# A change to a kernel

A Trainium2 kernel in raw Bass. Each change is traced through the code before it is run; then its result is given, and at the end why.

## The inputs

From the reference program:

~~~python
kernel_name = 'mk_cond_resid_d2_seqx_r2_8d22db'
~~~

The reference program's inputs, by name, type and shape:

~~~text
x: float32 [64, 128, 2048]
cond_128: float32 [64, 128]
fside_S_0: float32 [128]
L0_cond_weight: float32 [128, 32, 9]
L0_cond_c_weight: float32 [128, 128]
L1_cond_W0: float32 [128, 128]
L1_cond_b0: float32 [128]
L1_cond_W1: float32 [128, 128]
L1_cond_b1: float32 [128]
L1_cond_W2: float32 [128, 8]
L1_cond_b2: float32 [8]
L1_cond_weight: float32 [8, 128, 128, 1]
L1_cond_bias_k: float32 [8, 128]
~~~

## The kernel

This version passes the check below. Lines that stand in the diff are not repeated here, as marked.

~~~python
from contextlib import ExitStack
import concourse.bass as bass
from concourse import mybir
F32 = mybir.dt.float32
F32R = mybir.dt.float32r
ALU = mybir.AluOpType
ACT = mybir.ActivationFunctionType
AX = mybir.AxisListType
P = 128
PH = 4
U = 4
# ... lines 12 to 18 stand in the diff
def number(sample):
    n, k = sample
    return n * U + k
def done(sample, each=1, lag=0):
    n, k = sample
    return n * (U * each) + (k + 1 + lag) * each
def buf(sample):
    return sample[1] % 2
def uses(sample):
    n, k = sample
    return n * (U // 2) + k // 2
def at_least(eng, sem, value):
    if isinstance(value, int) and value <= 0:
        return
    eng.wait_ge(sem, value)
def cond_resid_kernel(nc, x, cond, bias, conv_w, ctx_w, w0, b0, w1, b1, w2, b2, mix_w, mix_b, out):
    NS, C, T = x.shape
    CG, K = conv_w.shape[1:]
    G = C // CG
    NK = mix_b.shape[0]
    N = T // PH
    M = K + PH - 1
    ROUNDS = NS // U
    PC = NK + 1
    CONV, MIX = 3 * M, 3 * G
    STEPS = CONV + MIX
    assert C == P and CG == Q and G == PH and N == 512 and K == 2 * PH + 1 and NS % U == 0
    assert NK * NS == 512 and LAG * (G - 1) < MIX + 1
    with ExitStack() as stack:
        def sb(name, shape, dt=F32):
            return stack.enter_context(nc.sbuf_tensor(name, shape, dt))
        def sem(name):
            return stack.enter_context(nc.semaphore(name))
        def two(make, name, *args):
            return [make(f"{name}{k}", *args) for k in range(2)]
        x_in = two(sb, "x_in", [P, T])
        x_ph = two(sb, "x_ph", [P, PH, N])
        x_hi = two(sb, "x_hi", [P, PH, N + 2], F32R)
        x_lo = two(sb, "x_lo", [P, PH, N + 2], F32R)
        def x_inner(tile):
            return tile[:, :, 1:N + 1]
        def x_halo(tile):
# ... lines 61 to 68 stand in the diff
        mix_sum_f = sb("mix_sum_f", [P, P])
        mix_f = sb("mix_f", [P, P])
        mix_parts = two(sb, "mix_parts", [P, 2, P], F32R)
        mix_rep = two(sb, "mix_rep", [P, G, 2, P], F32R)
        mix_dram = [nc.dram_tensor(f"mix_dram{k}", [P, 2, P], F32, kind="Internal").ap() for k in range(2)]
# ... lines 74 to 81 stand in the diff
        cond_nat = sb("cond_nat", [NS, P])
        cond_t = sb("cond_t", [P, NS])
        ctxw_t = sb("ctxw_t", [P, P])
        w0_sb = sb("w0_sb", [P, P])
        w1_sb = sb("w1_sb", [P, P])
        w2_sb = sb("w2_sb", [P, NK])
# ... lines 88 to 100 stand in the diff
        total = sb("total", [NS, 1])
# ... lines 102 to 125 stand in the diff
        cond_turned = sem("cond_turned")
        cond_copied = sem("cond_copied")
        mixw_turned = sem("mixw_turned")
        mixw_copied = sem("mixw_copied")
        mlp_mm = sem("mlp_mm")
        mlp_act = sem("mlp_act")
        soft = sem("soft")
        ctx_mm = sem("ctx_mm")
        ctx_made = sem("ctx_made")
        ctx_mix_mm = sem("ctx_mix_mm")
        att_mm = sem("att_mm")
# ... lines 137 to 148 stand in the diff
        mix_made = sem("mix_made")
        mix_stored = two(sem, "mix_stored")
# ... lines 151 to 156 stand in the diff
            return not isinstance(n, int) or 0 <= n < ROUNDS
        def is_sample(s, b):
# ... lines 159 to 171 stand in the diff
            def ahead(*values):
                for v in values:
                    if not isinstance(v, int):
                        sp.compute_val(v)
                return values
            def load(s):
                if not exists(s):
                    return
                b, taken = ahead(number(s), done(s, lag=-2))
                at_least(sp, x_split_ph, taken)
                sp.dma_start(x_in[buf(s)][:, :], x[b, :, :]).then_inc(x_loaded[buf(s)], DMA)
            def store_mix(s):
                if not exists(s):
                    return
                b = buf(s)
                made, taken = ahead(done(s), DMA * G * uses(s))
                sp.wait_ge(mix_made, made)
                at_least(sp, mix_loaded[b], taken)
                sp.dma_start(mix_dram[b][:, :, :], mix_parts[b][:, :, :].bitcast(F32)).then_inc(mix_stored[b], DMA)
            def load_mix(s):
                if not exists(s):
                    return
                b = buf(s)
                stored, mixed = ahead(DMA * (uses(s) + 1), done(s, PH, lag=-2))
                sp.wait_ge(mix_stored[b], stored)
                at_least(sp, z_ready, mixed)
                for r in range(PH):
# ... lines 199 to 292 stand in the diff
            def mix_step(s, r, i):
                if not exists(s):
                    return
# ... lines 296 to 334 stand in the diff
                if not exists(s):
                    return
                act.wait_ge(x_loaded[buf(s)], DMA * (uses(s) + 1))
# ... lines 338 to 383 stand in the diff
                if not exists(s):
                    return
                dve.wait_ge(x_split_ph, done(s))
                at_least(dve, y_ready, done(s, G, lag=-2))
                nc.vector.tensor_copy(x_inner(x_hi[buf(s)]), x_ph[buf(s)][:, :, :]).then_inc(x_hi_made, 1)
            def rest_x(s):
                if not exists(s):
                    return
                dve.wait_ge(x_hi_made, done(s))
                nc.vector.tensor_tensor(x_inner(x_lo[buf(s)]), x_ph[buf(s)][:, :, :],
                                        x_inner(x_hi[buf(s)]).bitcast(F32), ALU.subtract).then_inc(x_lo_made, 1)
            def rest_y(s, g):
                if not exists(s):
# ... lines 397 to 488 stand in the diff
                                            par[s[1]][:, ks].unsqueeze(2).broadcast_to([P, NK // 2, P]),
                                            ALU.mult).then_inc(prod_made, 1)
                pool.wait_ge(prod_made, done(s, 2))
                for n, half in enumerate((4, 2)):
                    nc.gpsimd.tensor_tensor(mix_prod[:, 0:half, :], mix_prod[:, 0:half, :],
                                            mix_prod[:, half:2 * half, :], ALU.add).then_inc(mix_sum, 1)
                    pool.wait_ge(mix_sum, done(s, 3, lag=-1) + n + 1)
                nc.gpsimd.tensor_tensor(mix_sum_f[:, :], mix_prod[:, 0, :], mix_prod[:, 1, :],
                                        ALU.add).then_inc(mix_sum, 1)
                pool.wait_ge(mix_sum, done(s, 3))
                nc.gpsimd.tensor_tensor(mix_f[:, :], mix_sum_f[:, :], ident[:, :], ALU.add)
                at_least(pool, mix_stored[buf(s)], DMA * uses(s))
                nc.gpsimd.tensor_tensor(mix_parts[buf(s)][:, 0, :], mix_sum_f[:, :], ident[:, :],
                                        ALU.add).then_inc(mix_hi_made, 1)
                pool.wait_ge(mix_hi_made, done(s))
                nc.gpsimd.tensor_tensor(mix_parts[buf(s)][:, 1, :], mix_f[:, :],
# ... lines 505 to 511 stand in the diff
        "L1_cond_W1", "L1_cond_b1", "L1_cond_W2", "L1_cond_b2", "L1_cond_weight", "L1_cond_bias_k"]
def kernel(**inputs):
    import numpy as np
    import concourse.bacc as bacc
    from concourse.bass_utils import run_bass_kernel_spmd
    nc = bacc.Bacc("TRN2", target_bir_lowering=False, num_devices=1)
    arrays, args = {}, []
    for name in _INS:
        a = np.ascontiguousarray(inputs[name])
        arrays[f"in_{name}_dram"] = a
        args.append(nc.dram_tensor(f"in_{name}_dram", a.shape, mybir.dt.from_np(a.dtype), kind="ExternalInput").ap())
    shape = inputs["x"].shape
    args.append(nc.dram_tensor("out_dram", shape, F32, kind="ExternalOutput").ap())
    cond_resid_kernel(nc, *args)
    r = run_bass_kernel_spmd(nc, [arrays], core_ids=[0])
    return r.results[0]["out_dram"]
~~~

## The check

Each version is built for the chip and then run in the instruction-level simulator with its race detector on. The run must end, and the outputs must be finite and agree with the reference within bounds. A version can fail by a data race, a semaphore race, a deadlock, NaN or inf, wrong values, a read of memory that it has not written, or a refusal by the build. The simulator fills memory that was never written with NaN and refuses most reads of bytes that still belong to an earlier tile. The race detector takes semaphore waits and drains, with what follows from them, as order. Queue order serves between TensorE's matmuls and transposes, except in the row-tile case below; on another engine it does not order a compute instruction's write after an earlier compute instruction's read, whatever the distance. It also counts as data races, when nothing orders them, two engines on one PSUM bank and 32-partition quadrant, reads included; two matmuls from different row tiles of one tiling mode into one bank and quadrant; and two Pool instructions in which different Q7 cores both read or both write the same 16 partitions, the cores being counted from each operand's start partition. A wait on an engine's compute instruction covers its earlier compute instructions. Most reads of SBUF or PSUM bytes last written under another tensor's name are refused, padding included.

## Change 1, to the kernel above

~~~diff
--- before.py
+++ after.py
@@ -12,7 +12,9 @@
 Q = 32
 DMA = 16
 AHEAD = 4
-LAG = 4
+LAG = 2
+MIX_LATE = 2
+OFFSETS = (0, 1, 4, 5, 8, 9, 2, 3, 6, 7, 10, 11)
 def after(sample, lag):
     n, k = sample
     return n + (k + lag) // U, (k + lag) % U
@@ -61,8 +63,8 @@
             return tile[:, :, 0:N + 2:N + 1]
         def x_at(tile, rows, m):
             return tile[rows, m % PH, m // PH:m // PH + N]
-        y_hi = two(sb, "y_hi", [P, G, N], F32R)
-        y_lo = two(sb, "y_lo", [P, G, N], F32R)
+        y_hi = [sb(f"y_hi{k}", [P, G, N], F32R) for k in range(U)]
+        y_lo = [sb(f"y_lo{k}", [P, G, N], F32R) for k in range(U)]
         z_out = two(sb, "z_out", [P, T])
         par = [sb(f"par{k}", [P, PC]) for k in range(U)]
         mix_prod = sb("mix_prod", [P, NK, P])
@@ -74,8 +76,6 @@
         cw_hi = sb("cw_hi", [P, M, P], F32R)
         cw_lo = sb("cw_lo", [P, M, P], F32R)
         cw_nat = sb("cw_nat", [P, CG, K])
-        cw_rep = sb("cw_rep", [P, K, G, CG])
-        wt_f = sb("wt_f", [P, K, Q])
         wt_hi = sb("wt_hi", [P, K, Q], F32R)
         wt_lo = sb("wt_lo", [P, K, Q], F32R)
         ctxw_nat = sb("ctxw_nat", [P, P])
@@ -88,13 +88,13 @@
         b2_sb = sb("b2_sb", [1, NK])
         cols = sb("cols", [P, 3])
         mixb_sb = sb("mixb_sb", [NK, P])
-        mixw_nat = sb("mixw_nat", [P, NK, P])
+        mixw_nat = z_out[0][:, 0:NK * P].rearrange("o (k i) -> o k i", k=NK)
         mixw_t = sb("mixw_t", [P, NK, P])
         h1 = sb("h1", [P, NS])
         h2 = sb("h2", [P, NS])
         ident = sb("ident", [P, P])
         ones = sb("ones", [NS, P])
-        logit = sb("logit", [NS, NK])
+        spare = sb("spare", [1, 2])
         top = sb("top", [NS, 1])
         ntop = sb("ntop", [NS, 1])
         expd = sb("expd", [NS, NK])
@@ -102,24 +102,24 @@
         inv = sb("inv", [NS, 1])
         att = sb("att", [NS, NK])
         mixb_t = sb("mixb_t", [P, NK])
-        aggb_prod = sb("aggb_prod", [P, NS, NK])
-        att_diag = sb("att_diag", [NS, NS, NK])
+        aggb_prod = z_out[1][:, 0:NS * NK].rearrange("p (s k) -> p s k", k=NK)
+        att_diag = z_out[1][0:NS, 1024:1024 + NS * NK].rearrange("p (s k) -> p s k", k=NK)
         ctx_c = sb("ctx_c", [P, NS])
         agg_b = sb("agg_b", [P, NS])
         table = sb("table", [P, NS, PC])
         ps = stack.enter_context(nc.psum_tensor("ps", [P, 8, 512], F32))
         y_ps = ps[:, 0:G, :]
         z_ps = ps[:, G:G + PH, :]
-        wt_ps = ps[:, 0:3, :].rearrange("p b (k o) -> p (b k) o", k=4)
-        weights_loaded = sem("weights_loaded")
+        wt_ps = ps[:, 0, 0:K * Q].rearrange("p (k o) -> p k o", k=K)
+        cond_loaded = sem("cond_loaded")
+        mlp_loaded = sem("mlp_loaded")
+        mixw_loaded = sem("mixw_loaded")
         conv_w_loaded = sem("conv_w_loaded")
         ident_made = sem("ident_made")
         consts_made = sem("consts_made")
         cw_cleared = sem("cw_cleared")
         halos_cleared = sem("halos_cleared")
-        taps_spread = sem("taps_spread")
         taps_turned = sem("taps_turned")
-        wt_copied = sem("wt_copied")
         wt_split = sem("wt_split")
         cw_hi_placed = sem("cw_hi_placed")
         cw_lo_placed = sem("cw_lo_placed")
@@ -137,12 +137,15 @@
         table_made = sem("table_made")
         x_loaded = two(sem, "x_loaded")
         x_split_ph = sem("x_split_ph")
+        x_first_split = sem("x_first_split")
+        x_first_half = sem("x_first_half")
         x_hi_made = sem("x_hi_made")
         x_lo_made = sem("x_lo_made")
         y_ready = sem("y_ready")
         y_hi_made = sem("y_hi_made")
         y_lo_made = sem("y_lo_made")
         par_made = sem("par_made")
+        par_first = sem("par_first")
         prod_made = sem("prod_made")
         mix_sum = sem("mix_sum")
         mix_hi_made = sem("mix_hi_made")
@@ -151,6 +154,7 @@
         mix_loaded = two(sem, "mix_loaded")
         z_ready = sem("z_ready")
         z_read = sem("z_read")
+        z_last_read = sem("z_last_read")
         z_stored = two(sem, "z_stored")
         def exists(sample):
             n, _ = sample
@@ -159,13 +163,17 @@
             return isinstance(s[0], int) and number(s) == b
         def pipeline(eng, slot):
             last = ROUNDS - 1
-            for k in range(U):
-                slot((0, k))
-            with eng.Fori(1, last) as n:
+            for s in range(2 * U):
+                slot((s // U, s % U))
+            with eng.Fori(2, last) as n:
                 for k in range(U):
                     slot((n, k))
-            for s in range(U * last, NS + 2):
+            for s in range(U * last, NS + 3):
                 slot((s // U, s % U))
+        def y_at(s):
+            return z_ps if is_sample(s, 1) else y_ps
+        def z_at(s):
+            return y_ps if is_sample(s, NS - 2) else z_ps
         block = stack.enter_context(nc.Block())
         @block.sync
         def _(sp):
@@ -199,94 +207,92 @@
                     sp.dma_start(mix_rep[b][Q * r:Q * r + Q, :, :, :].bitcast(F32).rearrange("c g h o -> c g (h o)"),
                                  mix_dram[b].rearrange("(g c) h o -> c g (h o)", g=G)).then_inc(mix_loaded[b], DMA)
             def store(s):
-                if not exists(s):
+                if not exists(s) or is_sample(s, NS - 1):
                     return
                 b, read = ahead(number(s), done(s, 2))
                 sp.wait_ge(z_read, read)
                 sp.dma_start(out[b, :, :], z_out[buf(s)][:, :]).then_inc(z_stored[buf(s)], DMA)
             sp.dma_start(cw_nat[:, :, :], conv_w[:, :, :]).then_inc(conv_w_loaded, DMA)
             load((0, 0))
-            for to, of in (
-                (cond_nat[:, :], cond[:, :]),
-                (ctxw_nat[:, :], ctx_w[:, :]),
-                (w0_sb[:, :], w0[:, :]),
-                (cols[:, 0:1], bias.rearrange("(c a) -> c a", a=1)),
-                (cols[:, 1:2], b0.rearrange("(c a) -> c a", a=1)),
-                (cols[:, 2:3], b1.rearrange("(c a) -> c a", a=1)),
-                (mixb_sb[:, :], mix_b[:, :]),
-                (w1_sb[:, :], w1[:, :]),
-                (w2_sb[:, :], w2[:, :]),
-                (b2_sb[:, :], b2.rearrange("(a k) -> a k", a=1)),
-                (mixw_nat[:, :, :], mix_w.rearrange("k o i a -> o k (i a)")),
-            ):
-                sp.dma_start(to, of).then_inc(weights_loaded, DMA)
+            sp.dma_start(mixw_nat[:, :, :], mix_w.rearrange("k o i a -> o k (i a)")).then_inc(mixw_loaded, DMA)
             load((0, 1))
             load((0, 2))
             load((0, 3))
             def slot(s):
+                load_mix(after(s, -1))
+                store(after(s, -3))
                 load(after(s, AHEAD))
                 store_mix(s)
-                store(after(s, -2))
-                load_mix(s)
             pipeline(sp, slot)
+            for h in range(2):
+                sp.wait_ge(z_last_read, 2 * h + 2)
+                sp.dma_start(out[NS - 1, :, h * (T // 2):(h + 1) * (T // 2)],
+                             z_out[(NS - 1) % 2][:, h * (T // 2):(h + 1) * (T // 2)]).then_inc(z_stored[(NS - 1) % 2], DMA)
             sp.wait_ge(z_stored[0], DMA * (NS // 2))
-            sp.wait_ge(z_stored[1], DMA * (NS // 2))
+            sp.wait_ge(z_stored[1], DMA * (NS // 2 + 1))
         @block.tensor
         def _(pe):
             pe.wait_ge(ident_made, 2)
-            pe.wait_ge(taps_spread, 1)
+            pe.wait_ge(conv_w_loaded, DMA)
             for k in range(K):
-                mm = pe.matmul(ps[:, k // 4, k % 4 * P:k % 4 * P + P],
-                               cw_rep[:, k, :, :].rearrange("o q c -> o (q c)"), ident[:, :],
-                               start=True, stop=k != K // 2)
+                for g in range(G):
+                    rows = slice(Q * g, Q * g + Q)
+                    mm = pe.matmul(wt_ps[rows, k, :], cw_nat[rows, :, k], ident[rows, rows],
+                                   start=True, stop=k != K // 2)
                 if k == K // 2:
-                    mm = pe.matmul(ps[:, k // 4, k % 4 * P:k % 4 * P + P], ident[:, :], ident[:, :],
-                                   start=False, stop=True)
+                    for g in range(G):
+                        rows = slice(Q * g, Q * g + Q)
+                        mm = pe.matmul(wt_ps[rows, k, :], ident[rows, rows], ident[rows, rows],
+                                       start=False, stop=True)
             mm.then_inc(taps_turned, 1)
-            def turn_cond():
-                pe.wait_ge(weights_loaded, DMA * 11)
-                pe.transpose(ps[:, 4, 0:NS], cond_nat[:, :], ident[0:NS, 0:NS])
-                pe.transpose(ps[:, 4, 3 * P:3 * P + NK], mixb_sb[:, :], ident[0:NK, 0:NK])
-                pe.transpose(ps[:, 4, P:2 * P], ctxw_nat[:, :], ident[:, :]).then_inc(cond_turned, 1)
-            def first_layer():
-                pe.wait_ge(cond_copied, 3)
-                pe.matmul(ps[:, 5, 0:NS], w0_sb[:, :], cond_t[:, :], start=True, stop=True).then_inc(mlp_mm, 1)
-                pe.matmul(ps[:, 4, 0:NS], ctxw_t[:, :], cond_t[:, :], start=True, stop=True).then_inc(ctx_mm, 1)
-            def turn_mixw():
-                for k in range(NK):
-                    mm = pe.transpose(ps[:, 6 + k // 4, k % 4 * P:k % 4 * P + P], mixw_nat[:, k, :], ident[:, :])
-                mm.then_inc(mixw_turned, 1)
-            def second_layer():
-                pe.wait_ge(mlp_act, 1)
-                pe.matmul(ps[:, 5, 0:NS], w1_sb[:, :], h1[:, :], start=True, stop=True).then_inc(mlp_mm, 1)
+            def keep_warm(times):
+                for _ in range(times):
+                    pe.matmul(ps[:, 3, 0:P], ident[:, :], ident[:, :], start=True, stop=True)
             def third_layer():
                 pe.wait_ge(mlp_act, 2)
                 pe.wait_ge(consts_made, 1)
                 pe.matmul(ps[0:NS, 5, 0:NK], h2[:, :], w2_sb[:, :], start=True, stop=False)
                 pe.matmul(ps[0:NS, 5, 0:NK], ones[0:1, 0:NS], b2_sb[:, :], start=False, stop=True).then_inc(mlp_mm, 1)
+            def attention():
+                pe.wait_ge(soft, 6)
+                pe.wait_ge(mixw_copied, 1)
+                pe.matmul(ps[:, 7, :], ones[:, :], att_diag.rearrange("p s k -> p (s k)"),
+                          start=True, stop=True).then_inc(att_mm, 1)
+            def context():
+                pe.wait_ge(cond_copied, 3)
+                pe.matmul(ps[:, 4, 0:NS], ctxw_t[:, :], cond_t[:, :], start=True, stop=True).then_inc(ctx_mm, 1)
             def context_mixed():
-                pe.wait_ge(mixw_copied, 1)
                 pe.wait_ge(ctx_made, 1)
                 for k in range(NK):
                     mm = pe.matmul(ps[:, 6, k * NS:(k + 1) * NS], mixw_t[:, k, :], ctx_c[:, :], start=True, stop=True)
                 mm.then_inc(ctx_mix_mm, 1)
-            def attention():
-                pe.wait_ge(soft, 7)
-                pe.matmul(ps[:, 7, :], ones[:, :], att_diag[:, :, :].rearrange("p s k -> p (s k)"),
-                          start=True, stop=True).then_inc(att_mm, 1)
-            between = {4: (turn_cond,), 10: (first_layer, turn_mixw), 20: (second_layer,), 28: (third_layer,),
-                       32: (context_mixed,), 44: (attention,)}
+            between = {4: third_layer, 20: context, 23: attention, 29: context_mixed}
             def conv_step(s, g, i):
                 if not exists(s):
                     return
                 rows = slice(Q * g, Q * g + Q)
                 if i == 0:
                     if g == 0:
-                        pe.wait_ge(x_lo_made, done(s))
-                    at_least(pe, y_lo_made, done(s, G, lag=-2) + g + 1)
-                m, term = i // 3, i % 3
-                w, xx = ((cw_hi, x_hi), (cw_lo, x_hi), (cw_hi, x_lo))[term]
-                mm = pe.matmul(y_ps[:, g, :], w[rows, m, :], x_at(xx[buf(s)], rows, m),
+                        if is_sample(s, 0):
+                            pe.wait_ge(x_first_half, 1)
+                        else:
+                            pe.wait_ge(x_hi_made, done(s))
+                    if is_sample(s, 1):
+                        if g == 0:
+                            pe.wait_ge(table_made, 2)
+                    elif is_sample(s, 2):
+                        pe.wait_ge(y_lo_made, g + 1)
+                    elif not is_sample(s, 0):
+                        pe.wait_ge(y_lo_made, done(s, G, lag=-2) + g + 1)
+                if g == 0 and i == M and is_sample(s, 0):
+                    pe.wait_ge(x_hi_made, 1)
+                if g == 0 and i == 2 * M:
+                    pe.wait_ge(x_lo_made, done(s))
+                if i < 2 * M:
+                    m, w, xx = OFFSETS[i // 2], (cw_hi, cw_lo)[i % 2], x_hi
+                else:
+                    m, w, xx = OFFSETS[i - 2 * M], cw_hi, x_lo
+                mm = pe.matmul(y_at(s)[:, g, :], w[rows, m, :], x_at(xx[buf(s)], rows, m),
                                start=i == 0, stop=i == CONV - 1)
                 if i == CONV - 1:
                     mm.then_inc(y_ready, 1)
@@ -296,39 +302,69 @@
                 rows = slice(Q * r, Q * r + Q)
                 if i == 0:
                     if r == 0:
-                        pe.wait_ge(y_lo_made, done(s, G))
                         pe.wait_ge(mix_loaded[buf(s)], DMA * G * (uses(s) + 1))
-                    at_least(pe, z_read, done(s, 2, lag=-2) + r // 2 + 1)
-                g, term = i // 3, i % 3
-                h, yy = ((0, y_hi), (1, y_hi), (0, y_lo))[term]
-                mm = pe.matmul(z_ps[:, r, :], mix_rep[buf(s)][rows, g, h, :], yy[buf(s)][rows, g, :],
+                    if is_sample(s, 0):
+                        pe.wait_ge(y_lo_made, G + r + 1)
+                    elif is_sample(s, NS - 2):
+                        pe.wait_ge(y_lo_made, G * (NS - 1) + r + 1)
+                    elif is_sample(s, NS - 1):
+                        if r % 2 == 0:
+                            pe.wait_ge(z_read, 2 * (NS - 3) + r // 2 + 1)
+                        if r == 0:
+                            pe.wait_ge(y_lo_made, G * NS)
+                    elif r % 2 == 0:
+                        pe.wait_ge(z_read, done(s, 2, lag=-2) + r // 2 + 1)
+                if i < 2 * G:
+                    g, h, yy = i // 2, i % 2, y_hi
+                else:
+                    g, h, yy = i - 2 * G, 0, y_lo
+                mm = pe.matmul(z_at(s)[:, r, :], mix_rep[buf(s)][rows, g, h, :], yy[s[1]][rows, g, :],
                                start=i == 0, stop=i == MIX - 1)
                 if i == MIX - 1:
                     mm.then_inc(z_ready, 1)
+            def steps(s):
+                if isinstance(s[0], int) and number(s) < MIX_LATE:
+                    return CONV
+                if isinstance(s[0], int) and number(s) >= NS:
+                    return MIX
+                return CONV + MIX
             def step(s, t, i):
-                if i < CONV:
+                if steps(s) == MIX:
+                    mix_step(after(s, -MIX_LATE), t, i)
+                elif i < CONV:
                     conv_step(s, t, i)
                 else:
-                    mix_step(after(s, -1), t, i - CONV)
+                    mix_step(after(s, -MIX_LATE), t, i - CONV)
             def slot(s):
-                for i in range(STEPS):
+                for i in range(steps(s)):
                     if is_sample(s, 0) and i in between:
-                        for part in between[i]:
-                            part()
+                        between[i]()
                     for t in range(PH):
                         if i >= LAG * t:
                             step(s, t, i - LAG * t)
-                        else:
-                            step(after(s, -1), t, i - LAG * t + STEPS)
+                        elif not is_sample(s, 0):
+                            step(after(s, -1), t, i - LAG * t + steps(after(s, -1)))
+            keep_warm(2)
+            pe.wait_ge(cond_loaded, DMA * 3)
+            pe.transpose(ps[:, 4, 0:NS], cond_nat[:, :], ident[0:NS, 0:NS])
+            pe.transpose(ps[:, 4, 3 * P:3 * P + NK], mixb_sb[:, :], ident[0:NK, 0:NK])
+            pe.transpose(ps[:, 4, P:2 * P], ctxw_nat[:, :], ident[:, :]).then_inc(cond_turned, 1)
+            pe.wait_ge(mixw_loaded, DMA)
+            for k in range(NK // 2):
+                pe.transpose(ps[:, 6, k * P:k * P + P], mixw_nat[:, k, :], ident[:, :])
+            pe.wait_ge(mlp_loaded, DMA * 7)
+            pe.wait_ge(cond_copied, 1)
+            pe.matmul(ps[:, 5, 0:NS], w0_sb[:, :], cond_t[:, :], start=True, stop=True).then_inc(mlp_mm, 1)
+            for k in range(NK // 2, NK):
+                mm = pe.transpose(ps[:, 7, (k - NK // 2) * P:(k - NK // 2) * P + P], mixw_nat[:, k, :], ident[:, :])
+            mm.then_inc(mixw_turned, 1)
+            pe.wait_ge(mlp_act, 1)
+            pe.matmul(ps[:, 5, 0:NS], w1_sb[:, :], h1[:, :], start=True, stop=True).then_inc(mlp_mm, 1)
+            keep_warm(4)
             pe.wait_ge(cw_hi_placed, PH)
             pe.wait_ge(cw_lo_placed, PH)
             pe.wait_ge(halos_cleared, 4)
             pipeline(pe, slot)
-        def copy_taps(eng, groups, write):
-            eng.wait_ge(taps_turned, 1)
-            for g in groups:
-                rows = slice(Q * g, Q * g + Q)
-                write(wt_f[rows, :, :], wt_ps[rows, 0:K, Q * g:Q * g + Q]).then_inc(wt_copied, 1)
         @block.scalar
         def _(act):
             def split_phases(s):
@@ -338,46 +374,70 @@
                 at_least(act, x_lo_made, done(s, lag=-2))
                 nc.scalar.activation(x_ph[buf(s)][:, :, :], x_in[buf(s)][:, :].rearrange("c (n q) -> c q n", q=PH),
                                      ACT.Copy).then_inc(x_split_ph, 1)
+            def split_half(h):
+                pair = slice(2 * h, 2 * h + 2)
+                return nc.scalar.activation(x_ph[0][:, pair, :],
+                                            x_in[0][:, :].rearrange("c (n q) -> c q n", q=PH)[:, pair, :], ACT.Copy)
             def round_y(s, g):
                 if not exists(s):
                     return
                 act.wait_ge(y_ready, done(s, G, lag=-1) + g + 1)
                 if g == 0:
-                    at_least(act, z_ready, done(s, PH, lag=-2))
-                nc.scalar.activation(y_hi[buf(s)][:, g, :], y_ps[:, g, :], ACT.Copy).then_inc(y_hi_made, 1)
+                    at_least(act, z_ready, done(s, PH, lag=-U))
+                nc.scalar.activation(y_hi[s[1]][:, g, :], y_at(s)[:, g, :], ACT.Copy).then_inc(y_hi_made, 1)
             def take_z(s, h):
-                if not exists(s):
+                if not exists(s) or is_sample(s, NS - 1):
                     return
                 act.wait_ge(z_ready, done(s, PH, lag=-1) + 2 * h + 2)
                 if h == 0:
                     act.wait_ge(par_made, done(s))
                     at_least(act, z_stored[buf(s)], DMA * uses(s))
                 pair = slice(2 * h, 2 * h + 2)
-                nc.scalar.activation(z_out[buf(s)][:, :].rearrange("c (n q) -> c q n", q=PH)[:, pair, :], z_ps[:, pair, :],
+                nc.scalar.activation(z_out[buf(s)][:, :].rearrange("c (n q) -> c n q", q=PH)[:, :, pair],
+                                     z_at(s)[:, pair, :].rearrange("c q n -> c n q"),
                                      ACT.Identity, bias=par[s[1]][:, NK:NK + 1]).then_inc(z_read, 1)
-            def copy(o, i):
-                return nc.scalar.activation(o, i, ACT.Copy)
-            split_phases((0, 0))
-            copy_taps(act, (2, 3), copy)
-            act.wait_ge(wt_split, 1)
-            act.wait_ge(cw_cleared, 1)
-            for r in range(PH):
-                copy(cw_hi[:, r:r + K, Q * r:Q * r + Q], wt_hi[:, :, :].bitcast(F32)).then_inc(cw_hi_placed, 1)
-            split_phases((0, 1))
-            act.wait_ge(weights_loaded, DMA * 11)
+            for to, of, loaded in (
+                (cond_nat[:, :], cond[:, :], cond_loaded),
+                (ctxw_nat[:, :], ctx_w[:, :], cond_loaded),
+                (mixb_sb[:, :], mix_b[:, :], cond_loaded),
+                (w0_sb[:, :], w0[:, :], mlp_loaded),
+                (cols[:, 1:2], b0.rearrange("(c a) -> c a", a=1), mlp_loaded),
+                (w1_sb[:, :], w1[:, :], mlp_loaded),
+                (cols[:, 2:3], b1.rearrange("(c a) -> c a", a=1), mlp_loaded),
+                (w2_sb[:, :], w2[:, :], mlp_loaded),
+                (b2_sb[:, :], b2.rearrange("(a k) -> a k", a=1), mlp_loaded),
+                (cols[:, 0:1], bias.rearrange("(c a) -> c a", a=1), mlp_loaded),
+            ):
+                act.dma_start(to, of).then_inc(loaded, DMA)
+            act.wait_ge(consts_made, 1)
+            nc.scalar.activation(spare[0:1, 0:1], ones[0:1, 0:1], ACT.Gelu)
+            act.wait_ge(x_loaded[0], DMA)
+            split_half(0).then_inc(x_first_split, 1)
+            act.wait_ge(mlp_loaded, DMA * 7)
             act.wait_ge(mlp_mm, 1)
             nc.scalar.activation(h1[:, :], ps[:, 5, 0:NS], ACT.Gelu, bias=cols[:, 1:2]).then_inc(mlp_act, 1)
+            split_half(1).then_inc(x_split_ph, 1)
             act.wait_ge(mlp_mm, 2)
             nc.scalar.activation(h2[:, :], ps[:, 5, 0:NS], ACT.Gelu, bias=cols[:, 2:3]).then_inc(mlp_act, 1)
-            act.wait_ge(soft, 3)
-            nc.scalar.activation(expd[:, :], logit[:, :], ACT.Exp, bias=ntop[:, 0:1]).then_inc(mlp_act, 1)
+            nc.scalar.activation(spare[0:1, 1:2], ones[0:1, 0:1], ACT.Exp)
+            act.wait_ge(soft, 2)
+            nc.scalar.activation(expd[:, :], ps[0:NS, 5, 0:NK], ACT.Exp, bias=ntop[:, 0:1]).then_inc(mlp_act, 1)
+            split_phases((0, 1))
             def slot(s):
-                take_z(after(s, -2), 0)
-                take_z(after(s, -2), 1)
+                take_z(after(s, -3), 0)
+                take_z(after(s, -3), 1)
                 split_phases(after(s, 2))
                 for g in range(G):
                     round_y(s, g)
             pipeline(act, slot)
+            act.wait_ge(par_made, NS)
+            act.wait_ge(z_stored[(NS - 1) % 2], DMA * (NS // 2 - 1))
+            act.wait_ge(z_ready, PH * (NS - 1) + 2)
+            for h in range(2):
+                n = slice(h * (N // 2), (h + 1) * (N // 2))
+                nc.scalar.activation(z_out[(NS - 1) % 2][:, :].rearrange("c (n q) -> c n q", q=PH)[:, n, 0:2],
+                                     z_ps[:, 0:2, n].rearrange("c q n -> c n q"),
+                                     ACT.Identity, bias=par[U - 1][:, NK:NK + 1]).then_inc(z_last_read, 1)
         @block.vector
         def _(dve):
             def round_x(s):
@@ -397,92 +457,108 @@
                     return
                 dve.wait_ge(y_hi_made, done(s, G, lag=-1) + g + 1)
                 if g == 0:
-                    at_least(dve, z_ready, done(s, PH, lag=-2))
-                nc.vector.tensor_tensor(y_lo[buf(s)][:, g, :], y_ps[:, g, :], y_hi[buf(s)][:, g, :].bitcast(F32),
+                    at_least(dve, z_ready, done(s, PH, lag=-U))
+                nc.vector.tensor_tensor(y_lo[s[1]][:, g, :], y_at(s)[:, g, :], y_hi[s[1]][:, g, :].bitcast(F32),
                                         ALU.subtract).then_inc(y_lo_made, 1)
-            dve.wait_ge(conv_w_loaded, DMA)
-            nc.vector.tensor_copy(cw_rep[:, :, :, :],
-                                  cw_nat[:, :, :].rearrange("o c k -> o k c").unsqueeze(2)
-                                  .broadcast_to([P, K, G, CG])).then_inc(taps_spread, 1)
-            copy_taps(dve, (0, 1), nc.vector.tensor_copy)
-            dve.wait_ge(wt_copied, PH)
-            nc.vector.tensor_copy(wt_hi[:, :, :], wt_f[:, :, :]).then_inc(wt_split, 1)
+            dve.wait_ge(taps_turned, 1)
+            nc.vector.tensor_copy(wt_hi[:, :, :], wt_ps).then_inc(wt_split, 1)
             dve.wait_ge(wt_split, 1)
-            nc.vector.tensor_tensor(wt_lo[:, :, :], wt_f[:, :, :], wt_hi[:, :, :].bitcast(F32),
+            nc.vector.tensor_tensor(wt_lo[:, :, :], wt_ps, wt_hi[:, :, :].bitcast(F32),
                                     ALU.subtract).then_inc(wt_split, 1)
+            dve.wait_ge(cond_turned, 1)
+            nc.vector.tensor_copy(cond_t[:, :], ps[:, 4, 0:NS]).then_inc(cond_copied, 1)
             dve.wait_ge(wt_split, 2)
             dve.wait_ge(cw_cleared, 2)
             for r in range(PH):
                 nc.vector.tensor_copy(cw_lo[:, r:r + K, Q * r:Q * r + Q], wt_lo[:, :, :].bitcast(F32)
                                       ).then_inc(cw_lo_placed, 1)
-            round_x((0, 0))
+            dve.wait_ge(x_first_split, 1)
+            nc.vector.tensor_copy(x_inner(x_hi[0])[:, 0:2, :], x_ph[0][:, 0:2, :]).then_inc(x_first_half, 1)
+            dve.wait_ge(x_split_ph, 1)
+            nc.vector.tensor_copy(x_inner(x_hi[0])[:, 2:4, :], x_ph[0][:, 2:4, :]).then_inc(x_hi_made, 1)
+            dve.wait_ge(mlp_mm, 3)
+            nc.vector.tensor_reduce(top[:, :], ps[0:NS, 5, 0:NK], AX.X, ALU.max).then_inc(soft, 1)
+            dve.wait_ge(soft, 1)
+            nc.vector.tensor_scalar(ntop[:, :], top[:, :], -1.0, None, ALU.mult).then_inc(soft, 1)
+            dve.wait_ge(x_first_half, 1)
             rest_x((0, 0))
-            dve.wait_ge(cond_turned, 1)
-            nc.vector.tensor_copy(cond_t[:, :], ps[:, 4, 0:NS]).then_inc(cond_copied, 1)
+            dve.wait_ge(mlp_act, 3)
+            nc.vector.tensor_reduce(total[:, :], expd[:, :], AX.X, ALU.add).then_inc(soft, 1)
+            dve.wait_ge(soft, 3)
+            nc.vector.reciprocal(inv[:, :], total[:, :]).then_inc(soft, 1)
+            dve.wait_ge(soft, 4)
+            nc.vector.tensor_scalar(att[:, :], expd[:, :], inv[:, 0:1], None, ALU.mult).then_inc(soft, 1)
             nc.vector.tensor_copy(ctxw_t[:, :], ps[:, 4, P:2 * P]).then_inc(cond_copied, 1)
             nc.vector.tensor_copy(mixb_t[:, :], ps[:, 4, 3 * P:3 * P + NK]).then_inc(cond_copied, 1)
-            round_x((0, 1))
-            dve.wait_ge(ctx_mm, 1)
-            nc.vector.tensor_scalar(ctx_c[:, :], ps[:, 4, 0:NS], cols[:, 0:1], None, ALU.add).then_inc(ctx_made, 1)
             dve.wait_ge(mixw_turned, 1)
             nc.vector.tensor_copy(mixw_t[:, :, :].rearrange("i k o -> i (k o)"),
                                   ps[:, 6:8, :].rearrange("i b n -> i (b n)")).then_inc(mixw_copied, 1)
-            dve.wait_ge(mlp_mm, 3)
-            nc.vector.tensor_copy(logit[:, :], ps[0:NS, 5, 0:NK]).then_inc(soft, 1)
-            dve.wait_ge(soft, 1)
-            nc.vector.tensor_reduce(top[:, :], logit[:, :], AX.X, ALU.max).then_inc(soft, 1)
-            dve.wait_ge(soft, 2)
-            nc.vector.tensor_scalar(ntop[:, :], top[:, :], -1.0, None, ALU.mult).then_inc(soft, 1)
-            dve.wait_ge(mlp_act, 3)
-            nc.vector.tensor_reduce(total[:, :], expd[:, :], AX.X, ALU.add).then_inc(soft, 1)
-            dve.wait_ge(soft, 4)
-            nc.vector.reciprocal(inv[:, :], total[:, :]).then_inc(soft, 1)
             dve.wait_ge(soft, 5)
-            nc.vector.tensor_scalar(att[:, :], expd[:, :], inv[:, 0:1], None, ALU.mult).then_inc(soft, 1)
-            dve.wait_ge(soft, 6)
-            nc.vector.tensor_tensor(att_diag[:, :, :], ident[0:NS, 0:NS].unsqueeze(2).broadcast_to([NS, NS, NK]),
+            nc.vector.tensor_tensor(att_diag, ident[0:NS, 0:NS].unsqueeze(2).broadcast_to([NS, NS, NK]),
                                     att[:, :].unsqueeze(1).broadcast_to([NS, NS, NK]), ALU.mult).then_inc(soft, 1)
-            rest_x((0, 1))
+            dve.wait_ge(ctx_mm, 1)
+            nc.vector.tensor_scalar(ctx_c[:, :], ps[:, 4, 0:NS], cols[:, 0:1], None, ALU.add).then_inc(ctx_made, 1)
             dve.wait_ge(att_mm, 1)
             nc.vector.tensor_copy(table[:, :, 0:NK], ps[:, 7, :].rearrange("p (s k) -> p s k", k=NK)
                                   ).then_inc(table_made, 1)
             dve.wait_ge(ctx_mix_mm, 1)
-            nc.vector.tensor_tensor(aggb_prod[:, :, :], ps[:, 6, :].rearrange("p (k s) -> p s k", k=NK),
+            nc.vector.tensor_tensor(aggb_prod, ps[:, 6, :].rearrange("p (k s) -> p s k", k=NK),
                                     mixb_t[:, :].unsqueeze(1).broadcast_to([P, NS, NK]),
                                     ALU.add).then_inc(table_made, 1)
-            dve.wait_ge(table_made, 2)
-            nc.vector.tensor_tensor(aggb_prod[:, :, :], aggb_prod[:, :, :], table[:, :, 0:NK],
-                                    ALU.mult).then_inc(table_made, 1)
-            dve.wait_ge(table_made, 3)
-            nc.vector.tensor_reduce(agg_b[:, :], aggb_prod[:, :, :], AX.X, ALU.add).then_inc(table_made, 1)
-            dve.wait_ge(table_made, 4)
-            nc.vector.tensor_tensor(table[:, :, NK:NK + 1].rearrange("p s a -> p (s a)"), agg_b[:, :],
-                                    ctx_c[:, :], ALU.add).then_inc(table_made, 1)
+            round_x((0, 1))
+            rest_x((0, 1))
+            def finish_table():
+                dve.wait_ge(table_made, 2)
+                nc.vector.tensor_tensor(aggb_prod, aggb_prod, table[:, :, 0:NK], ALU.mult).then_inc(table_made, 1)
+                dve.wait_ge(table_made, 3)
+                nc.vector.tensor_reduce(agg_b[:, :], aggb_prod, AX.X, ALU.add).then_inc(table_made, 1)
+                dve.wait_ge(table_made, 4)
+                nc.vector.tensor_tensor(table[:, :, NK:NK + 1].rearrange("p s a -> p (s a)"), agg_b[:, :],
+                                        ctx_c[:, :], ALU.add).then_inc(table_made, 1)
             def slot(s):
                 if not is_sample(s, 0):
                     round_x(after(s, 1))
                     rest_x(after(s, 1))
                 for g in range(G):
                     rest_y(s, g)
+                if is_sample(s, 0):
+                    finish_table()
             pipeline(dve, slot)
+            dve.wait_ge(par_made, NS)
+            dve.wait_ge(z_stored[(NS - 1) % 2], DMA * (NS // 2 - 1))
+            dve.wait_ge(z_ready, PH * NS)
+            for h in range(2):
+                n = slice(h * (N // 2), (h + 1) * (N // 2))
+                nc.vector.tensor_scalar(z_out[(NS - 1) % 2][:, :].rearrange("c (n q) -> c n q", q=PH)[:, n, 2:4],
+                                        z_ps[:, 2:4, n].rearrange("c q n -> c n q"),
+                                        par[U - 1][:, NK:NK + 1], None, ALU.add).then_inc(z_last_read, 1)
         @block.gpsimd
         def _(pool):
             nc.gpsimd.memset(ident[:, :], 0.0).then_inc(ident_made, 1)
             pool.wait_ge(ident_made, 1)
             nc.gpsimd.affine_select(out=ident[:, :], in_=ident[:, :], compare_op=ALU.not_equal, fill=1.0,
                                     base=0, pattern=[[-1, P]], channel_multiplier=1).then_inc(ident_made, 1)
+            nc.gpsimd.memset(ones[:, :], 1.0).then_inc(consts_made, 1)
             for part in (cw_hi, cw_lo):
                 nc.gpsimd.memset(part[:, :, :].bitcast(F32), 0.0).then_inc(cw_cleared, 1)
             for part in (x_hi, x_lo):
                 for k in range(2):
                     nc.gpsimd.memset(x_halo(part[k]).bitcast(F32), 0.0).then_inc(halos_cleared, 1)
-            nc.gpsimd.memset(ones[:, :], 1.0).then_inc(consts_made, 1)
+            pool.wait_ge(wt_split, 1)
+            pool.wait_ge(cw_cleared, 1)
+            for r in range(PH):
+                nc.gpsimd.tensor_copy(cw_hi[:, r:r + K, Q * r:Q * r + Q], wt_hi[:, :, :].bitcast(F32)
+                                      ).then_inc(cw_hi_placed, 1)
             def mix_matrix(s):
                 if not exists(s):
                     return
                 at_least(pool, z_read, done(s, 2, lag=-U))
-                nc.gpsimd.tensor_copy(par[s[1]][:, :], table[:, number(s), :]).then_inc(par_made, 1)
-                pool.wait_ge(par_made, done(s))
+                if is_sample(s, 0):
+                    nc.gpsimd.tensor_copy(par[0][:, 0:NK], table[:, 0, 0:NK]).then_inc(par_first, 1)
+                    pool.wait_ge(par_first, 1)
+                else:
+                    nc.gpsimd.tensor_copy(par[s[1]][:, :], table[:, number(s), :]).then_inc(par_made, 1)
+                    pool.wait_ge(par_made, done(s))
                 for k in range(0, NK, NK // 2):
                     ks = slice(k, k + NK // 2)
                     nc.gpsimd.tensor_tensor(mix_prod[:, ks, :], mixw_t[:, ks, :],
@@ -505,7 +581,10 @@
                                         mix_parts[buf(s)][:, 0, :].bitcast(F32),
                                         ALU.subtract).then_inc(mix_made, 1)
                 pool.wait_ge(mix_made, done(s))
-            pool.wait_ge(table_made, 5)
+                if is_sample(s, 0):
+                    pool.wait_ge(table_made, 5)
+                    nc.gpsimd.tensor_copy(par[0][:, NK:PC], table[:, 0, NK:PC]).then_inc(par_made, 1)
+            pool.wait_ge(table_made, 1)
             pool.wait_ge(mixw_copied, 1)
             pipeline(pool, mix_matrix)
 _INS = ["x", "cond_128", "fside_S_0", "L0_cond_weight", "L0_cond_c_weight", "L1_cond_W0", "L1_cond_b0",
~~~

### Trace

1. The diff, in order.
- Constants: LAG 4→2, MIX_LATE=2, OFFSETS (12 entries).
- y_hi/y_lo grow to U=4 buffers. cw_rep, wt_f and logit go. mixw_nat becomes a view of z_out[0]; aggb_prod and att_diag become views of z_out[1].
- wt_ps becomes bank 0, columns 0:288. Load semaphores are split; x_first_split, x_first_half, par_first and z_last_read are added.
- pipeline runs 8 head slots, Fori 2..14, then a tail to NS+2. y_at/z_at swap banks 0-3 and 4-7 for samples 1 and NS-2.
- SP: slot is reordered and the last store is split in two.
- PE: tap turning per 32-row tile, keep_warm in bank 3, new `between`, mix two samples late.
- ACT: issues weight DMAs, splits sample 0 in halves, and evacuates half of the last sample.
- DVE: reordered preamble, finish_table, and the other half of the last sample. Pool: places cw_hi and copies par[0] in two parts.

2. Shapes: NS·NK=512 and NK=4+4 in the mix tree, so NK=8 and NS=64. T=2048, N=512, M=12, CONV=36, MIX=12. The assert `LAG*(G-1) < MIX+1` is 6<13. SBUF in bytes per partition: x_in 16384, x_ph 16384, x_hi+x_lo 32896, y 65536, z_out 16384, cw 12288, mix_rep 8192, and roughly 20 KiB more. The sum stays well below 208 KiB.

3. Taps. Are the 32-row matmuls into bank 0 a conflict? Row tile g writes partitions 32g..32g+31 only, so each quadrant has one row tile. At k=4 the `start=False` matmul adds to its own columns, whose bits were set by k=4's start in that quadrant. The next start clears bits and not data. DVE reads after `taps_turned` 1. The first conv write to bank 0 follows `cw_lo_placed` 4, which DVE raises after its wait for wt_split 2.

4. Preamble banks. Bank 4: the transposes are read by three copies, and context() waits cond_copied 3. Bank 5: layer 2 waits mlp_act 1, layer 3 waits mlp_act 2. DVE reads it for top, and ACT's exp waits soft 2, so the two reads are apart. Banks 6 and 7 are rewritten after mixw_copied 1. Soft counts are top 1, ntop 2, total 3, inv 4, att 5, att_diag 6, which match the waits.

5. Loads: cond_loaded has 3 DMAs and mlp_loaded has 7 (w0, b0, w1, b1, w2, b2, bias). Waits are 3·16 and 7·16. DVE reads cols[:,0:1] after ctx_mm, raised by PE after its mlp_loaded wait.

6. Aliases. mixw_nat is last read by PE transposes, and take_z(0) waits z_ready 2. att_diag is read by attention(), also before z_ready. aggb_prod is last read at table_made 4; take_z(1) waits par_made 2, and Pool raises par_made 1 only after table_made 5. The tensor name stays z_out throughout.

7. Sample 0 in halves: OFFSETS[0..5]=0,1,4,5,8,9 have phases 0,1, ready at x_first_half 1. At g=0, i=12 PE waits x_hi_made 1, before every other g reaches 12. At i=24 it waits x_lo_made 1.

8. Bank swaps. Conv 1 in banks 4-7 waits table_made 2, which follows all DVE reads of 4, 6, 7 and, through mlp_act 3, ACT's read of 5. Conv 2 waits y_lo_made g+1. Conv 3 waits 8+g+1, sample 2's group g. Mix 0 waits 4+r+1, sample 1's group r. Middle mix s waits z_read 2(s-1)+r//2+1, sample s-1's half; odd r follows its even neighbour in the PE queue. Mix 62 in banks 0-3 waits 4·63+r+1. Mix 63 in banks 4-7 waits z_read 122+r//2+1, sample 61. Every reuse is covered, and row tile t always writes bank t or 4+t.

9. Does mix s see its own y? Conv s+2 has waited y_lo_made 4(s+1)+1, above 4s+4. For 63 the line `pe.wait_ge(y_lo_made, G * NS)` does it.

10. Deadlock by the first slots. SP load(2) waits x_split_ph 1 (split_half(1)), and load(3) waits 2, after exp. exp needs soft 2, hence mlp_mm 3 at PE step 4, which needs x_first_half and the placed weights; DVE raised that half before waiting for mlp_mm 3. SP slot 3 load_mix(2) waits z_ready 4, from mix 0 in PE slot 2, whose matrix SP loaded in slot 1. SP slot 4 load_mix(3) waits z_ready 8, from PE slot 3. No cycle appears.

11. Tail of PE: slots 64 and 65 have 12 steps, and slot 66 drains the lagging steps of 65. z_ready order holds, since mix 61's r=3 ends at step 5 of slot 64 and mix 62's r=0 at step 11.

12. Last sample. ACT waits z_ready 254, then for h=0,1 writes phases 0,1 of half h with `.then_inc(z_last_read, 1)`. DVE waits z_ready 256, then for h=0,1 writes phases 2,3 of half h with the same increment. SP runs `sp.wait_ge(z_last_read, 2 * h + 2)`, so 2 for h=0. Which two increments meet 2? The intended pair is ACT h=0 and DVE h=0. Nothing orders ACT's h=1 after DVE's h=0: ACT has no wait between its two instructions, and it may begin two z_ready counts sooner. ACT's two increments alone can meet the wait, as can DVE's two. The Trainium skill's big-picture page says the engines run in parallel and synchronise only through semaphores, so no queue closes this.

13. Consequence: SP's DMA of z_out[1][:,0:1024] can read columns of phases 2,3 while DVE h=0 is still writing them. The h=1 wait of 4 takes all four increments and is sound. z_stored[1] totals 31+2=33, as its final wait says. ACT and DVE read banks 4,5 and 6,7 apart.

14. Remaining: Pool's par[0] columns 0:8 come from table at table_made 1, and column 8 after 5. The lines that were left out for split_phases' further waits are not needed for this verdict.

15. Ranking: the one fault found is the z_last_read wait of 2, fed by two unordered engines. It exists on every schedule as a wait that different increments can meet. The data race on z_out[1] is its consequence and could be reported in its place. The forecast is a semaphore race.

Verdict before the run: it fails with a semaphore race (chance of passing: 6 in 100).

### Result

The version failed with a semaphore race.

~~~text
SemaphoreRace: SP (I-368) waits for semaphore $146 z_last_read >= 2, which can be met by Activation (I-4163) (incremented it to 1), Activation (I-4164) (incremented it to 2) and also by DVE (I-4496) (incremented it to 3), DVE (I-4497) (incremented it to 4): on hardware the wait may pass after either.
~~~

## Trying a fix

Step 12 found it: the message's I-4163 and I-4164 are ACT's two increments, I-4496 and I-4497 DVE's, and I-368 is SP's `z_last_read` wait for 2. A repair must prove each engine's half; one count per engine does, without ordering ACT against DVE.

~~~diff
--- before.py
+++ after.py
@@ -155,5 +155,5 @@
         z_ready = sem("z_ready")
         z_read = sem("z_read")
-        z_last_read = sem("z_last_read")
+        z_last_read = two(sem, "z_last_read")
         z_stored = two(sem, "z_stored")
         def exists(sample):
@@ -226,5 +226,6 @@
             pipeline(sp, slot)
             for h in range(2):
-                sp.wait_ge(z_last_read, 2 * h + 2)
+                for part in z_last_read:
+                    sp.wait_ge(part, h + 1)
                 sp.dma_start(out[NS - 1, :, h * (T // 2):(h + 1) * (T // 2)],
                              z_out[(NS - 1) % 2][:, h * (T // 2):(h + 1) * (T // 2)]).then_inc(z_stored[(NS - 1) % 2], DMA)
@@ -438,5 +439,5 @@
                 nc.scalar.activation(z_out[(NS - 1) % 2][:, :].rearrange("c (n q) -> c n q", q=PH)[:, n, 0:2],
                                      z_ps[:, 0:2, n].rearrange("c q n -> c n q"),
-                                     ACT.Identity, bias=par[U - 1][:, NK:NK + 1]).then_inc(z_last_read, 1)
+                                     ACT.Identity, bias=par[U - 1][:, NK:NK + 1]).then_inc(z_last_read[0], 1)
         @block.vector
         def _(dve):
@@ -532,5 +533,5 @@
                 nc.vector.tensor_scalar(z_out[(NS - 1) % 2][:, :].rearrange("c (n q) -> c n q", q=PH)[:, n, 2:4],
                                         z_ps[:, 2:4, n].rearrange("c q n -> c n q"),
-                                        par[U - 1][:, NK:NK + 1], None, ALU.add).then_inc(z_last_read, 1)
+                                        par[U - 1][:, NK:NK + 1], None, ALU.add).then_inc(z_last_read[1], 1)
         @block.gpsimd
         def _(pool):
~~~

Each semaphore now has one incrementing engine, so a wait for h + 1 can only mean that engine's half h, and both waits precede the DMA of that half. The first final store's increment of `z_stored[1]` also comes after both engines' waits for 31 stores. One more semaphore is needed, and no cycle is added. The remaining risk is a second fault in the reordered preamble or the bank swaps that this message hid. Chance of passing: 84 in 100.

The patched version passed the check.

The run confirms that one count per engine closes the race, and it shows no second fault, though the patched version was not run on a chip. It cures the fault: each wait now proves the half of one engine, and ACT and DVE stay unordered. Nothing of the change is given up, and SP gains one wait per half. The second wait of each kind matters only at h=1, where the old total of 4 was already sound. No other printed semaphore with an intermediate wait is raised by two engines.

## Why change 1 failed

The deciding rule comes from the message: a wait is refused when different increments can meet it. Where the increments are equal, as here, one that the wait does not count is safe only if it is ordered after the wait or after the increments that the wait counts; ACT's h=1 and DVE's h=0 have neither order. The Trainium skill's architecture page supports it, since engines synchronise only through semaphores. Before the change, ACT alone raised `z_read` for every sample's store, so any count named the same writes.

By the code, a chip could be harmed too: the DMA of columns 0:1024 of `z_out[1]` could start before DVE's h=0 write has landed, and store old bytes in phases 2 and 3 (not run on a chip).

The trace in hindsight. The forecast of the trace was right, and step 12 decided it.

Three details are false, without effect on the verdict. Step 10 says z_ready 4 comes "from mix 0 in PE slot 2". Row tile 3 lags by 2·3=6 steps, so its last step, 47, issues at 53, which is step 5 of slot 3. Likewise the eighth z_ready, "from PE slot 3", comes at step 5 of slot 4.

Step 9 says that conv s+2 has waited y_lo_made 4(s+1)+1, with 63 as the only exception. Conv 2 waits only g+1, as step 8 says, and conv 64 does not exist. Mix 0 and mix 62 see their own y through their own waits, `pe.wait_ge(y_lo_made, G + r + 1)` and `pe.wait_ge(y_lo_made, G * (NS - 1) + r + 1)`, which ask for 5 and 253 at r=0 where 4 and 252 are needed.

Step 14 speaks of left-out lines with further `split_phases` waits, but there are none: the kernel prints the wait on `x_loaded` and the diff's context prints the one on `x_lo_made`. Nothing rested on this.

The patched version settles, for this checker, that the bank swaps, aliases and start-up order hold. The race on `z_out[1]` in step 13 is the consequence of the same wait, and it is gone with it.

To carry over. When a change lets two engines write parts of one buffer and both increment one semaphore in several rounds, check every intermediate wait value. Where the increments are equal, as here, each one that the wait does not count must be ordered after the wait, or after the increments that it counts; otherwise the value does not show that the intended writes are done.
